# A change to a kernel

A Trainium2 kernel in raw Bass. Each change is traced through the code before it is run; then its result is given, and at the end why.

## The inputs

The reference program's inputs, by name, type and shape:

~~~text
L0_attn_a_x: float32 [16, 256, 128]
L0_attn_a_Wq: float32 [128, 128]
L0_attn_a_bq: float32 [128]
L0_attn_a_Wk: float32 [128, 128]
L0_attn_a_bk: float32 [128]
L0_attn_a_Wv: float32 [128, 128]
L0_attn_a_bv: float32 [128]
L0_attn_a_Wp: float32 [128, 128]
L0_attn_a_bp: float32 [128]
L0_attn_b_Wq: float32 [128, 128]
L0_attn_b_bq: float32 [128]
L0_attn_b_Wk: float32 [128, 128]
L0_attn_b_bk: float32 [128]
L0_attn_b_Wv: float32 [128, 128]
L0_attn_b_bv: float32 [128]
L0_attn_b_Wo: float32 [128, 128]
L0_attn_b_bo: float32 [128]
L0_attn_b_rel_emb: float32 [257, 8]
L0_ffn_gate_weight: float32 [8, 128]
L0_ffn_w1: float32 [8, 512, 128]
L0_ffn_b1: float32 [8, 512]
L0_ffn_w2: float32 [8, 128, 512]
L0_ffn_b2: float32 [8, 128]
~~~

## The kernel

This version passes the check below. Parts that the changes do not touch are left out, as marked.

~~~python
from contextlib import ExitStack
import concourse.bass as bass
from concourse import mybir
F32 = mybir.dt.float32
F16 = mybir.dt.float16
I32 = mybir.dt.int32
ALU = mybir.AluOpType
ACT = mybir.ActivationFunctionType
AX = mybir.AxisListType
P = 128
B, T, D = 16, 256, 128
NT = B * T
TILES = NT // P
HEADS, DH = 16, 8
G = 4
SLOTS = HEADS // G
KH = T // P
NB = 2
PAIRS = B // NB
GT = NB * T
QH = T // 2
QCOLS = NB * HEADS * QH
EXPERTS, HID = 8, 512
HC = HID // P
BLOCKS = NT // 512
GATED = 4 * 128 * 6
EPS = 1e-5
REL = 2 * T - 1
REL_MAX = 128
MROW = 24
MSCALE = 256.0
SCALE = float(DH) ** -0.5
ONE = 2
BLK = 10
class Setup:
    def __init__(self, sem):
        self.x = sem("x")
        self.consts = sem("consts")
        self.weights = sem("weights")
        self.alpha = sem("alpha")
        self.sign = sem("sign")
        self.binar = sem("binar")
        self.tr = sem("tr")
        self.evac = sem("evac")
        self.split = sem("split")
        self.ready = sem("ready")
        self.ones = sem("ones")
# ... lines 48 to 57 left out
        self.high = sem("high")
        self.low = sem("low")
        self.logit = sem("logit")
        self.logit_out = sem("logit_out")
class Attention:
    def __init__(self, sem):
        self.bias = sem("bias")
        self.proj = sem("proj")
        self.evac = sem("evac")
        self.t16 = sem("t16")
        self.split = sem("split")
        self.qm = sem("qm")
        self.v = sem("v")
        self.v_out = sem("v_out")
        self.e = sem("e")
        self.e_high = sem("e_high")
        self.e_low = sem("e_low")
        self.s1 = sem("s1")
        self.s1_used = sem("s1_used")
# ... lines 77 to 93 left out
    def __init__(self, sem):
        self.cnt = sem("cnt")
        self.tot = sem("tot")
        self.step = sem("step")
        self.gate = sem("gate")
# ... lines 99 to 103 left out
        self.gst = sem("gst")
# ... lines 105 to 110 left out
        self.gated = sem("gated")
# ... lines 112 to 115 left out
def network(nc, x, wa, wb, bias_a, bias_b, bv_a, bv_b, bp_a, bp_b, rel, masks, ident, gate, w1, b1, w2, b2, out):
    with ExitStack() as ctx:
        def sb(name, shape, dt):
            return ctx.enter_context(nc.sbuf_tensor(name, shape, dt))
# ... lines 120 to 127 left out
        mask = sb("mask", [P, 2], F32)
# ... lines 129 to 131 left out
        qkb = [sb(f"qkb{n}", [P, 2 * SLOTS], F32) for n in "ab"]
# ... lines 133 to 140 left out
        gt32 = sb("gt32", [P, EXPERTS], F32)
        b1s = sb("b1s", [P, EXPERTS * HC], F32)
        b2s = sb("b2s", [EXPERTS, D], F32)
        share = sb("share", [P, 16384], F16)
        w1h, w1l, w2h, w2l = (share[:, 4096 * n:4096 * n + 4096] for n in range(4))
        qm = [share[:, 8192 * n:8192 * n + 8192] for n in range(2)]
        ks = [sb(f"ks{n}", [P, SLOTS * GT], F16) for n in range(2)]
        qs = sb("qs", [P, SLOTS * GT], F16)
        x32 = sb("x32", [P, 4, 512], F32)
        t16 = sb("t16", [P, 2, 512], F16)
        vp = [sb(f"vp{n}", [P, NB * KH * HEADS * 32], F32) for n in range(2)]
        pt = sb("pt", [P, 4, KH * G * QH], F32)
        rmax = sb("rmax", [P, KH, P], F32)
        r2 = sb("r2", [P, P], F32)
        m3 = sb("m3", [P, 32], F32)
        m3h = sb("m3h", [P, 32], F16)
        osb = sb("osb", [P, SLOTS * QH], F32)
        rden = sb("rden", [P, HEADS], F32)
        asb = sb("asb", [P, P], F32)
        ats = sb("ats", [P, P], F32)
        lg = sb("lg", [P, TILES * EXPERTS], F32)
        cnt = sb("cnt", [P, 3], F16)
        tv = sb("tv", [P, 8], F32)
        ti = sb("ti", [P, 11], I32)
        flags = sb("flags", [P, 3], F32)
        big = sb("big", [P, 32768], F16)
# ... lines 167 to 180 left out
        gst = big[:, 20480:20544].bitcast(F32)
        gtt = big[0:EXPERTS, 20544:21568].bitcast(F32)
        xn = big[:, 28672:30720].bitcast(F32).rearrange("p (a b) -> p a b", a=2)
        zt = big[:, 31232:31744].bitcast(F32)
        junk = [big[:, 31744 + 256 * n:32000 + 256 * n] for n in range(3)]
        ps = ctx.enter_context(nc.psum_tensor("ps", [P, 8, 512], F32))
        def region(u):
            return ps[:, 2 + u % 3, :]
        def sem(phase):
            return lambda name: ctx.enter_context(nc.semaphore(f"{phase}_{name}"))
        su = Setup(sem("setup"))
        LN = [LayerNorm(sem(f"ln{n}")) for n in range(4)]
        AT = [Attention(sem(f"attn{n}")) for n in "ab"]
        TH = [Threshold(sem(f"thr{n}")) for n in range(2)]
        FF = [Experts(sem(f"ffn{n}")) for n in range(2)]
        out_done = ctx.enter_context(nc.semaphore("out_done"))
        block = ctx.enter_context(nc.Block())
        def heads(cols, b, slot):
            return cols.rearrange("p (g b s q) -> p g b s q", g=G, b=NB, s=SLOTS)[:, :, b, slot, :]
        def since(eng, sem, n):
            if not isinstance(n, int) or n > 0:
                eng.wait_ge(sem, n)
        @block.sync
        def _(sp):
# ... lines 205 to 214 left out
            for a in range(2):
# ... lines 216 to 227 left out
                if a == 1:
                    sp.wait_ge(s.s2, 32 * PAIRS)
                    for dst, src in ((raw1, w1), (raw2, w2)):
                        sp.dma_start(dst, src).then_inc(FF[1].raw, 16)
            sp.wait_ge(FF[1].gated, ONE + BLOCKS * EXPERTS)
            for n in range(4):
                sp.dma_start(out[:, 1024 * n:1024 * n + 1024], xs[:, 1024 * n:1024 * n + 1024]).then_inc(out_done, 16)
            sp.wait_ge(out_done, 64)
        QUERIES = range(4)
        KEYS_VALUES = range(4, 10)
        def beside(p, qh, projections, rel_on):
            t, pn = 2 * p + qh + 1, p + 1 + qh
            return [("relative", k, t) for k in range(16)] * rel_on + [("first", k, t) for k in range(16)] \
                + [("maxima", 0, t)] + [("project", k, pn) for k in projections]
        def before(rel_on):
            return [("project", k, 0) for k in range(10)] + [("project", k, 1) for k in QUERIES] \
                + beside(0, -1, [], rel_on)
        def portion(v, part, items, projections):
            n = len(items) - len(projections) - 1
            if v < 6:
                c = 2 * v + part
                return range(n * c // 12, n * (c + 1) // 12 + (c == 11))
            return range(n + 1 + len(projections) * (v - 6) // 2, n + 1 + len(projections) * (v - 5) // 2) if part else []
        def bank(n):
            return ps[:, (0, 1, 5)[n % 3], :]
        def pe_setup(pe):
            pe.wait_ge(su.consts, 176)
            pe.wait_ge(su.weights, 48)
            for k in range(2 * BLK):
                raw = rawa if k < BLK else rawb
                if k == 0:
                    pe.wait_ge(su.binar, 1)
                if k >= 2:
                    pe.wait_ge(su.evac, k - 1)
                kk = k % BLK
                nc.tensor.transpose(ps[:, k % 2, 0:P], raw[:, kk * P:kk * P + P], ident32[:]).then_inc(su.tr, 1)
        def groups(first, rest):
            return [(first, 0), (first, 1)], [(rest, 0), (first, 2), (rest, 1), (first, 3)], [(rest, 6), (rest, 7)]
        def pe_ln(pe, s, logits):
            def transposes(n, j):
                pe.wait_ge(s.normed, n + 1)
                pe.wait_ge(s.normed2, n + 1)
                since(pe, s.low, n - 1)
                for t in range(4):
                    m = nc.tensor.transpose(ps[:, j, t * P:t * P + P], xn[:, j, t * P:t * P + P], ident32[:])
                m.then_inc(s.tr, 1)
            def scores(n, j):
                if not logits:
                    return
                pe.wait_ge(s.low, n + 1)
                for t in range(4):
                    c = (n * 4 + t) * P
                    o = ps[:, 2, bass.ds((n * 4 + t) * EXPERTS, EXPERTS)]
                    nc.tensor.matmul(o, xh[:, bass.ds(c, P)], gth[:], start=True, stop=False)
                    nc.tensor.matmul(o, xh[:, bass.ds(c, P)], gtl[:], start=False, stop=False)
                    m = nc.tensor.matmul(o, xl[:, bass.ds(c, P)], gth[:], start=False, stop=True)
                m.then_inc(s.logit, 1)
# ... lines 285 to 292 left out
        def pe_attn(pe, a):
            s = AT[a]
            rel_on = a == 1
            def left(kind, k, x):
                if kind == "relative":
                    pe.wait_ge(s.e_low, 16 * x + k + 1)
                elif kind == "first":
                    pe.wait_ge(s.s1_used, 16 * x + k + 1)
                elif kind == "maxima":
                    pe.wait_ge(s.m3, x + 1)
                elif k < 8:
                    pe.wait_ge(s.evac, 8 * x + k + 1)
                else:
                    pe.wait_ge(s.v_out, 4 * x + 2 * (k - 7))
# ... lines 307 to 322 left out
            def relative(o, u, p, par, qh):
                kh, qc = u // 8, u % 8
                if u == 0:
                    pe.wait_ge(s.qm, 8 * p + 4 * qh + 4)
                cols = qm[par][:, qh * QCOLS:(qh + 1) * QCOLS]
                for j in range(16):
                    q = qc * 16 + j
                    w0 = T - 1 - (qh * QH + q) + kh * P
                    m = nc.tensor.matmul(o[:, j * 32:j * 32 + 32], relh[:, w0:w0 + P],
                                         cols[:, q:q + (NB * HEADS - 1) * QH + 1:QH], start=True, stop=True)
                m.then_inc(s.e, 1)
            def scores(o, b, slot, kh, par, qh, low):
                o = o.rearrange("p (g q) -> p g q", g=G)
                kcol = slot * GT + b * T + kh * P
                m = nc.tensor.matmul(o, ks[par][:, kcol:kcol + P],
                                     heads(qm[par][:, qh * QCOLS:(qh + 1) * QCOLS], b, slot), start=True, stop=not rel_on)
                if rel_on:
                    e = slice(kh * QCOLS, (kh + 1) * QCOLS)
                    m = nc.tensor.matmul(o, ident16[:], heads(eh[qh][:, e], b, slot), start=False, stop=not low)
                    if low:
                        m = nc.tensor.matmul(o, ident16[:], heads(el[qh][:, e], b, slot), start=False, stop=True)
                return m
            def first_pass(o, w, p, par, qh):
                b, slot, kh = w // 8, w // 2 % 4, w % 2
                if w == 0:
                    pe.wait_ge(s.split, 8 * (p + 1))
                    pe.wait_ge(s.qm, 8 * p + 4 * qh + 4)
                    if rel_on:
                        pe.wait_ge(s.e_high, 16 * (2 * p + qh + 1))
                scores(o, b, slot, kh, par, qh, False).then_inc(s.s1, 1)
            def max_transpose(o, t):
                pe.wait_ge(s.r2, t + 1)
                nc.tensor.transpose(o[:, 0:P], r2[:], ident32[:]).then_inc(s.rt, 1)
            def work(items, n, p, par, qh):
                if n >= 3:
                    left(*items[n - 3])
                kind, k, x = items[n]
                if kind == "project":
                    prep(bank(n), k, x)
                elif kind == "relative":
                    relative(bank(n), k, p, par, qh)
                elif kind == "first":
                    first_pass(bank(n), k, p, par, qh)
                else:
                    max_transpose(bank(n), x)
# ... lines 368 to 393 left out
            def out_transpose(n):
                pe.wait_ge(s.o_copy, n + 1)
                since(pe, s.x_new, n)
                for slot in range(SLOTS):
                    m = nc.tensor.transpose(ps[:, 7, slot * QH:slot * QH + QH], osb[:, slot * QH:slot * QH + QH],
                                            ident32[:])
                m.then_inc(s.ot, 1)
            def back_transpose(n):
                pe.wait_ge(s.a, n + 1)
                nc.tensor.transpose(ps[:, 7, 0:P], asb[:], ident32[:]).then_inc(s.at, 1)
            def project(n):
                pe.wait_ge(s.at_copy, n + 1)
                nc.tensor.matmul(ps[:, 7, 0:P], ats[:], wpt[a][:], start=True, stop=True).then_inc(s.pp, 1)
            def step(p, par, qh, projections, first=False, ahead=True):
                t = 2 * p + qh
                pn, parn, qn = (p, par, 1) if qh == 0 else (p + 1, 1 - par, 0)
                items = beside(p, qh, projections, rel_on)
                for v in range(8):
                    second_pass(v, t, par, qh)
                    if v == 0 and ahead:
                        if qh == 0:
                            pe.wait_ge(s.evac, 8 * PAIRS if isinstance(p, int) and p == PAIRS - 1 else 8 * p + 12)
                        else:
                            pe.wait_ge(s.v_out, 4 * (p + 2))
                    for part in range(2):
                        if part == 0 and not first:
                            if v == 0:
                                pv(7, t - 1, p if qh else p - 1, par if qh else 1 - par)
                            if v == 1:
                                out_transpose(2 * t - 1)
                            if v == 2:
                                back_transpose(2 * t - 1)
                            if v == 3:
                                project(2 * t - 1)
                        if part == 0 and v == 5:
                            out_transpose(2 * t)
                        if part == 1 and v:
                            pv(v - 1, t, p, par)
                        if part == 1 and v == 6:
                            back_transpose(2 * t)
                        if part == 1 and v == 7:
                            project(2 * t)
                        for n in portion(v, part, items, projections) if ahead else []:
                            work(items, n, pn, parn, qn)
            pe.wait_ge(LN[2 * a].low, 8)
            items = before(rel_on)
            for n in range(len(items)):
# ... lines 441 to 455 left out
        def pe_threshold(pe, s):
            pe.wait_ge(s.cnt, 1)
            nc.tensor.matmul(ps[:, 6, 0:1], ones16[:], cnt[:, 0:1], start=True, stop=True).then_inc(s.tot, 1)
            with pe.Fori(0, 15) as i:
                pe.wait_ge(s.cnt, 3 * i + 4)
                nc.tensor.matmul(ps[:, 6, 0:3], ones16[:], cnt[:], start=True, stop=True).then_inc(s.tot, 1)
            pe.wait_ge(s.cnt, 47)
            nc.tensor.matmul(ps[:, 6, 0:1], ones16[:], cnt[:, 0:1], start=True, stop=True).then_inc(s.tot, 1)
        def pe_ffn(pe, s, ln):
            def up(i, e):
                for c in range(HC):
                    n = HC * (EXPERTS * i + e) + c
                    since(pe, s.gelu, ONE + n - HC + 1)
                    w = slice(e * HID + c * P, e * HID + c * P + P)
                    tok = bass.ds(i * 512, 512)
                    nc.tensor.matmul(ps[:, c, :], w1h[:, w], xh[:, tok], start=True, stop=False)
                    nc.tensor.matmul(ps[:, c, :], w1h[:, w], xl[:, tok], start=False, stop=False)
                    nc.tensor.matmul(ps[:, c, :], w1l[:, w], xh[:, tok], start=False, stop=True).then_inc(s.mm1, 1)
            def down(i, e):
                n = EXPERTS * i + e
                hi, lo = ((hh, hl), (hh2, hl2))[e % 2]
                pe.wait_ge(s.low, ONE + HC * (n + 1))
                pe.wait_ge(s.high, HC * (n + 1))
                pe.wait_ge(s.gated, ONE + n - 1)
                for t in range(4):
                    for c in range(HC):
                        h = slice(c * 512 + t * P, c * 512 + t * P + P)
                        w = slice((e * HC + c) * P, (e * HC + c + 1) * P)
                        o = ps[:, 4 + e % 2, t * P:t * P + P]
                        nc.tensor.matmul(o, hi[:, h], w2h[:, w], start=c == 0, stop=False)
                        nc.tensor.matmul(o, hi[:, h], w2l[:, w], start=False, stop=False)
                        m = nc.tensor.matmul(o, lo[:, h], w2h[:, w], start=False, stop=c == HC - 1)
                m.then_inc(s.mm2, 1)
            def tokens(i, last):
                for e in range(1, EXPERTS + 1 - last):
                    up(i + e // EXPERTS, e % EXPERTS)
                    if e == 1:
                        pe.wait_ge(s.gst, i + 1)
                        pe.wait_ge(s.b2_used, ONE + i)
                        for t in range(4):
                            m = nc.tensor.transpose(ps[0:EXPERTS, 6, t * P:t * P + P],
                                                    gst[:, t * EXPERTS:(t + 1) * EXPERTS], ident32[:])
                        m.then_inc(s.gT, 1)
                    if e == 2:
                        pe.wait_ge(s.gTs, i + 1)
                        for t in range(4):
                            m = nc.tensor.matmul(ps[:, 7, t * P:t * P + P], gtt[:, t * P:t * P + P], b2s[:],
                                                 start=True, stop=True)
                        m.then_inc(s.b2, 1)
                    down(i, e - 1)
            pe.wait_ge(ln.low, 8)
            pe.wait_ge(ln.logit_out, 1)
            pe.wait_ge(s.w_high, 2)
# ... lines 509 to 515 left out
        def _(pe):
# ... lines 517 to 528 left out
            pe_ffn(pe, FF[1], LN[3])
        def act_ln(act, s):
            def normalise(n, j):
                since(act, s.tr, n - 1)
                for t in range(2, 4):
                    k = n * 4 + t
                    m = nc.scalar.activation(xn[:, j, t * P:t * P + P], xs[:, bass.ds(k * P, P)], ACT.Identity,
                                             bias=lnv[:, 3, bass.ds(k, 1)], scale=lnv[:, 7, bass.ds(k, 1)])
                m.then_inc(s.normed2, 1)
            def high(n, j):
                act.wait_ge(s.tr, n + 1)
                nc.scalar.activation(xh[:, bass.ds(n * 512, 512)], ps[:, j, :], ACT.Copy).then_inc(s.high, 1)
            act.wait_ge(s.col, 1)
            nc.scalar.activation(lnv[:, 3, :], lnv[:, 2, :], ACT.Sqrt).then_inc(s.sqrt, 1)
            act.wait_ge(s.cols, 1)
            begin, loop, end = groups(normalise, high)
            for stage, n in begin:
                stage(n, n % 2)
            with act.Fori(0, 3) as i:
                for stage, n in loop:
                    stage(2 * i + n, n % 2)
            for stage, n in end:
                stage(n, n % 2)
        def act_attn(act, a):
            s = AT[a]
            rel_on = a == 1
            def evacuate(o, k, p):
                act.wait_ge(s.proj, 8 * p + k + 1)
                since(act, s.split, 8 * p + k - 3)
                nc.scalar.activation(x32[:, k % 4, :], o, ACT.Identity, bias=qkb[a][:, k:k + 1])\
                  .then_inc(s.evac, 1)
            def relative_high(o, u, t, qh):
                kh, qc = u // 8, u % 8
                act.wait_ge(s.e, 16 * t + u + 1)
                if u == 0:
                    since(act, s.s2, 16 * (t - 1))
                src = o.rearrange("p (q n) -> p n q", q=16)
                dst = eh[qh][:, kh * QCOLS:(kh + 1) * QCOLS].rearrange("p (n q) -> p n q", q=QH)[
                    :, :, qc * 16:qc * 16 + 16]
                nc.scalar.activation(dst, src, ACT.Copy).then_inc(s.e_high, 1)
            def work(items, n, qh):
                kind, k, x = items[n]
                if kind == "project" and k < 8:
                    evacuate(bank(n), k, x)
                elif kind == "relative":
                    relative_high(bank(n), k, x, qh)
            def exponential(v, t):
                since(act, s.pv, 8 * t + v - 3)
                for kh in range(KH):
                    u = KH * v + kh
                    act.wait_ge(s.s2, 16 * t + u + 1)
                    nc.scalar.activation(pt[:, v % 4, 512 * kh:512 * kh + 512], region(u), ACT.Exp, scale=SCALE)\
                       .then_inc(s.exp, 1)
            def out_copy(n):
                act.wait_ge(s.pv, 4 * (n + 1))
                since(act, s.ot, n)
                nc.scalar.activation(osb[:], ps[:, 6, :], ACT.Copy).then_inc(s.o_copy, 1)
            def back_copy(n):
                act.wait_ge(s.at, n + 1)
                nc.scalar.activation(ats[:], ps[:, 7, 0:P], ACT.Copy).then_inc(s.at_copy, 1)
            def step(p, par, qh, projections, first=False, ahead=True):
                t = 2 * p + qh
                items = beside(p, qh, projections, rel_on)
                for v in range(8):
                    exponential(v, t)
                    if not first:
                        if v == 0:
                            out_copy(2 * t - 1)
                        if v == 2:
                            back_copy(2 * t - 1)
                    for part in range(2):
                        if part == 1 and v == 4:
                            out_copy(2 * t)
                        if part == 1 and v == 6:
                            back_copy(2 * t)
                        for n in portion(v, part, items, projections) if ahead else []:
                            work(items, n, 1 - qh)
# ... lines 606 to 618 left out
            back_copy(4 * PAIRS - 1)
        def act_ffn(act, s):
            def gelu(i, e):
                for c in range(HC):
                    n = HC * (EXPERTS * i + e) + c
                    act.wait_ge(s.mm1, n + 1)
                    since(act, s.low, ONE + n - HC + 1)
                    nc.scalar.activation(h32[:, c * 512:c * 512 + 512], ps[:, c, :], ACT.Gelu_apprx_tanh,
                                         bias=b1s[:, e * HC + c:e * HC + c + 1]).then_inc(s.gelu, 1)
            gelu(0, 0)
            with act.Fori(0, BLOCKS - 1) as i:
                for e in range(1, EXPERTS + 1):
                    gelu(i + e // EXPERTS, e % EXPERTS)
            for e in range(1, EXPERTS):
                gelu(BLOCKS - 1, e)
        @block.scalar
        def _(act):
            act.wait_ge(su.weights, 48)
            act.wait_ge(su.ones, 5)
            nc.scalar.activation(sg, rawa, ACT.Sign).then_inc(su.sign, 1)
            for n in range(4):
                if n % 2:
                    act.wait_ge(FF[n // 2].raw, 32)
                    act.wait_ge(AT[n // 2].s2, 32 * PAIRS)
                    nc.scalar.activation(w1h, raw1, ACT.Copy).then_inc(FF[n // 2].w_high, 1)
                    nc.scalar.activation(w2h, raw2, ACT.Copy).then_inc(FF[n // 2].w_high, 1)
                act_ln(act, LN[n])
                if n % 2 == 0:
                    act_attn(act, n // 2)
                else:
                    act_ffn(act, FF[n // 2])
        def dve_setup(v):
            nc.vector.memset(vp[0][:], 0.0).then_inc(su.ones, 1)
            nc.vector.memset(vp[1][:], 0.0).then_inc(su.ones, 1)
            nc.vector.memset(ones16[:], 1.0).then_inc(su.ones, 1)
            v.wait_ge(su.ones, 3)
# ... lines 655 to 661 left out
            v.wait_ge(su.alpha, 2)
            nc.vector.tensor_scalar(alpha[:], alpha[:], 1.0 / D, None, ALU.mult).then_inc(su.alpha, 1)
            v.wait_ge(su.sign, 1)
            v.wait_ge(su.alpha, 3)
            nc.vector.tensor_tensor(sg, sg, rawa, ALU.subtract).then_inc(su.alpha, 1)
            v.wait_ge(su.alpha, 4)
            nc.vector.tensor_tensor(rawa, rawa, sg, ALU.add).then_inc(su.alpha, 1)
            v.wait_ge(su.alpha, 5)
            blocks = rawa.rearrange("p (n c) -> p n c", c=P)
# ... lines 671 to 693 left out
            nc.vector.scalar_tensor_tensor(out=relh[:], in0=tmp16[:, 0:REL], scalar=mask[:, 1:2], in1=rawr,
                                           op0=ALU.mult, op1=ALU.add).then_inc(su.split, 1)
        def statistics(k, s):
            nc.vector.bn_stats(stats[:, bass.ds(k, 1), :].rearrange("p a b -> p (a b)"), xs[:, bass.ds(k * P, P)])\
              .then_inc(s.stats, 1)
# ... lines 699 to 701 left out
            def link(m):
                n[0] += 1
                m.then_inc(s.rstd, 1)
                v.wait_ge(s.rstd, n[0])
# ... lines 706 to 724 left out
            def normalise(n, j):
                since(v, s.tr, n - 1)
                for t in range(2):
                    k = n * 4 + t
                    m = nc.vector.tensor_scalar(xn[:, j, t * P:t * P + P], xs[:, bass.ds(k * P, P)],
                                                lnv[:, 0, bass.ds(k, 1)], lnv[:, 7, bass.ds(k, 1)],
                                                ALU.subtract, ALU.mult)
                m.then_inc(s.normed, 1)
            def low(n, j):
                v.wait_ge(s.high, n + 1)
                nc.vector.tensor_tensor(xl[:, bass.ds(n * 512, 512)], ps[:, j, :], xh[:, bass.ds(n * 512, 512)],
                                        ALU.subtract).then_inc(s.low, 1)
# ... lines 737 to 747 left out
        def dve_attn(v, a):
            s = AT[a]
            rel_on = a == 1
            def prep(o, k, p, par):
                if k < 8:
                    if k == 0:
                        since(v, s.qm, 8 * p)
                    if k == 4:
                        since(v, s.s2, 32 * (p - 1))
                    v.wait_ge(s.evac, 8 * p + k + 1)
                    nc.vector.tensor_copy(t16[:, k % 2, :], x32[:, k % 4, :]).then_inc(s.t16, 1)
                    dst, c = (qs, 0) if k < SLOTS else (ks[par], 1)
                    v.wait_ge(s.t16, 8 * p + k + 1)
                    nc.vector.scalar_tensor_tensor(out=dst[:, (k % SLOTS) * GT:(k % SLOTS + 1) * GT],
                                                   in0=t16[:, k % 2, :], scalar=mask[:, c:c + 1], in1=x32[:, k % 4, :],
                                                   op0=ALU.mult, op1=ALU.add).then_inc(s.split, 1)
                else:
                    v.wait_ge(s.v, 2 * p + k - 7)
                    if k == 8:
                        since(v, s.pv, 16 * (p - 1))
                    for j in range(2):
                        t = 2 * (k - 8) + j
                        nc.vector.tensor_tensor(
                            vp[par][:, t * 512:t * 512 + 512].rearrange("p (n c) -> p n c", c=32)[:, :, 0:DH],
                            o[:, j * P:j * P + P].rearrange("p (n c) -> p n c", c=DH),
                            bv[a][:].rearrange("p (n c) -> p n c", c=DH), ALU.add).then_inc(s.v_out, 1)
            def relative_low(o, u, t, qh):
                kh, qc = u // 8, u % 8
                v.wait_ge(s.e_high, 16 * t + u + 1)
                src = o.rearrange("p (q n) -> p n q", q=16)
                hi, lo = (e[qh][:, kh * QCOLS:(kh + 1) * QCOLS].rearrange("p (n q) -> p n q", q=QH)[
                    :, :, qc * 16:qc * 16 + 16] for e in (eh, el))
                nc.vector.tensor_tensor(lo, src, hi, ALU.subtract).then_inc(s.e_low, 1)
            def reduce(o, w, t):
                b, slot, kh = w // 8, w // 2 % 4, w % 2
                v.wait_ge(s.s1, 16 * t + w + 1)
                dst = rmax[:, kh, :].rearrange("p (g b s q) -> p g b s q", g=G, b=NB, s=SLOTS)[:, :, b, slot, :]
                nc.vector.tensor_reduce(dst, o.rearrange("p (g q k) -> p g q k", g=G, k=32), AX.X, ALU.max,
                                        apply_transpose=True).then_inc(s.s1_used, 1)
                if w == 15:
                    v.wait_ge(s.s1_used, 16 * (t + 1))
                    nc.vector.tensor_tensor(r2[:], rmax[:, 0, :], rmax[:, 1, :], ALU.max).then_inc(s.r2, 1)
            def maxima(o, t):
                v.wait_ge(s.rt, t + 1)
                nc.vector.tensor_reduce(m3[:], o[:, 0:P].rearrange("p (k q) -> p q k", k=4), AX.X, ALU.max)\
                  .then_inc(s.m3, 1)
                v.wait_ge(s.m3, t + 1)
                nc.vector.tensor_scalar(m3h[:], m3[:], -1.0 / MSCALE, None, ALU.mult).then_inc(s.m3h, 1)
            def work(items, n, par, qh):
                kind, k, x = items[n]
                if kind == "project":
                    prep(bank(n), k, x, par)
                elif kind == "relative":
                    relative_low(bank(n), k, x, qh)
                elif kind == "first":
                    reduce(bank(n), k, x)
                else:
                    maxima(bank(n), x)
            def normalise(n):
                v.wait_ge(s.ot, n + 1)
                o = ps[:, 7, :].rearrange("p (h c) -> p h c", c=32)
                nc.vector.reciprocal(rden[:].unsqueeze(2), o[:, :, DH:DH + 1]).then_inc(s.rden, 1)
                v.wait_ge(s.rden, n + 1)
                nc.vector.tensor_tensor(asb[:].rearrange("p (h c) -> p h c", c=DH), o[:, :, 0:DH],
                                        rden[:].unsqueeze(2).broadcast_to([P, HEADS, DH]), ALU.mult).then_inc(s.a, 1)
            def residual(n, tile):
                v.wait_ge(s.pp, n + 1)
                xc = xs[:, bass.ds(tile * P, P)]
                nc.vector.tensor_tensor(xc, xc, ps[:, 7, 0:P], ALU.add).then_inc(s.x_new, 1)
            def after(n, tile):
                v.wait_ge(s.x_new, n + 1)
                statistics(tile, LN[2 * a + 1])
            def step(p, par, qh, projections, first=False, ahead=True):
                t = 2 * p + qh
                items = beside(p, qh, projections, rel_on)
                for c in range(8):
                    if not first:
                        if c == 1:
                            normalise(2 * t - 1)
                        if c == 3:
                            residual(2 * t - 1, 4 * (p if qh else p - 1) + 2 + (1 - qh))
                        if c in (0, 4):
                            after(2 * t - 2 + c // 4, 4 * (p if qh else p - 1) + c // 2 + (1 - qh))
                    if c == 5:
                        normalise(2 * t)
                    for part in range(2):
                        for n in portion(c, part, items, projections) if ahead else []:
                            work(items, n, par if qh else 1 - par, 1 - qh)
                    if c == 7:
                        residual(2 * t, 4 * p + qh)
            items = before(rel_on)
            for n in range(len(items)):
                work(items, n, n // 10 % 2 if items[n][0] == "project" else 0, 0)
            v.wait_ge(s.bias, 4)
            step(0, 0, 0, KEYS_VALUES, first=True)
            with v.Fori(0, PAIRS // 2 - 1) as i:
                for par in range(2):
                    step(2 * i + par, par, 1, QUERIES)
                    step(2 * i + par + 1, 1 - par, 0, KEYS_VALUES)
            last = PAIRS - 2
            step(last, 0, 1, [])
            step(last + 1, 1, 0, [])
# ... lines 850 to 854 left out
        def dve_threshold(v, s):
            n = [0]
            def link(m):
                n[0] += 1
                m.then_inc(s.step, 1)
                v.wait_ge(s.step, n[0])
# ... lines 861 to 864 left out
            total = NT * EXPERTS
            nc.vector.tensor_scalar(junk[0], lg[:], 0.0, 0.0, ALU.is_lt, ALU.add, accum_out=cnt[:, 0:1]).then_inc(s.cnt, 1)
            v.wait_ge(s.tot, 1)
            link(nc.vector.tensor_scalar(neg, ps[:, 6, 0:1], float(GATED), None, ALU.is_ge))
            link(nc.vector.tensor_scalar(sgn, neg, -2.0, 1.0, ALU.mult, ALU.add))
            link(nc.vector.tensor_scalar(need, neg, float(2 * GATED - total - 1), float(total - GATED + 1),
                                         ALU.mult, ALU.add))
            link(nc.vector.tensor_scalar(zt, lg[:], sgn, None, ALU.mult))
            link(nc.vector.memset(have, 0))
            for k in range(3):
                link(nc.vector.memset(tv[:, 5 + k:6 + k], float((k + 1) * 2 ** 29)))
            link(nc.vector.tensor_copy(cand, digits))
            base = n[0]
            with v.Fori(0, 15) as i:
                v.wait_ge(s.step, base + 7 * i)
                for k in range(3):
                    nc.vector.tensor_scalar(junk[k], zt, cand[:, k:k + 1].bitcast(F32), 0.0, ALU.is_ge, ALU.add,
                                            accum_out=cnt[:, k:k + 1]).then_inc(s.cnt, 1)
                nc.vector.tensor_scalar(place, digits, 0.25, None, ALU.mult).then_inc(s.step, 1)
                v.wait_ge(s.step, base + 7 * i + 1)
                nc.vector.tensor_tensor(nxt, place, have.broadcast_to([P, 3]), ALU.bitwise_or).then_inc(s.step, 1)
                v.wait_ge(s.tot, i + 2)
                nc.vector.tensor_scalar(flags[:], ps[:, 6, 0:3], need, 0.0, ALU.is_ge, ALU.add, accum_out=reached)\
                  .then_inc(s.step, 1)
                v.wait_ge(s.step, base + 7 * i + 3)
                nc.vector.tensor_scalar(got, reached, digits[:, 0:1], None, ALU.mult).then_inc(s.step, 1)
                v.wait_ge(s.step, base + 7 * i + 4)
                nc.vector.tensor_tensor(cand, nxt, got.broadcast_to([P, 3]), ALU.bitwise_or).then_inc(s.step, 1)
                nc.vector.tensor_tensor(have, have, got, ALU.bitwise_or).then_inc(s.step, 1)
                nc.vector.tensor_scalar(digits, digits, 0.25, None, ALU.mult).then_inc(s.step, 1)
            n[0] = base + 7 * 15
            v.wait_ge(s.step, n[0])
            nc.vector.tensor_scalar(junk[0], zt, cand[:, 1:2].bitcast(F32), 0.0, ALU.is_ge, ALU.add,
                                    accum_out=cnt[:, 0:1]).then_inc(s.cnt, 1)
            v.wait_ge(s.tot, 17)
            link(nc.vector.tensor_scalar(got, ps[:, 6, 0:1], need, None, ALU.is_ge))
            link(nc.vector.tensor_tensor(have, have, got, ALU.bitwise_or))
            link(nc.vector.tensor_scalar(kth, have.bitcast(F32), sgn, None, ALU.mult))
            nc.vector.scalar_tensor_tensor(out=lg[:], in0=lg[:], scalar=kth, in1=lg[:], op0=ALU.is_ge, op1=ALU.mult)\
              .then_inc(s.gate, 1)
            v.wait_ge(s.gate, 1)
        def dve_ffn(v, s, ln):
            def split(i, e):
                n = EXPERTS * i + e
                hi, lo = ((hh, hl), (hh2, hl2))[e % 2]
                v.wait_ge(s.mm2, ONE + n - 1)
                for c in range(HC):
                    v.wait_ge(s.high, HC * n + c + 1)
                    w = slice(c * 512, c * 512 + 512)
                    nc.vector.tensor_tensor(lo[:, w], h32[:, w], hi[:, w], ALU.subtract).then_inc(s.low, 1)
            def gated(i, e):
                v.wait_ge(s.mm2, ONE + EXPERTS * i + e + 1)
                v.wait_ge(s.gated, ONE + EXPERTS * i + e)
                if e == 2:
                    v.wait_ge(s.b2_used, ONE + i + 1)
                for t in range(4):
                    xc = xs[:, bass.ds(i * 512 + t * P, P)]
                    m = nc.vector.scalar_tensor_tensor(out=xc, in0=ps[:, 4 + e % 2, t * P:t * P + P],
                                                       scalar=gst[:, t * EXPERTS + e:t * EXPERTS + e + 1], in1=xc,
                                                       op0=ALU.mult, op1=ALU.add)
                m.then_inc(s.gated, 1)
                if e == EXPERTS - 1 and ln:
                    v.wait_ge(s.gated, ONE + EXPERTS * (i + 1))
                    for t in range(4):
                        statistics(4 * i + t, ln)
            def tokens(i, last):
                v.wait_ge(s.gated, ONE + EXPERTS * i)
                nc.vector.tensor_copy(gst, lg[:, bass.ds(i * 32, 32)]).then_inc(s.gst, 1)
                for e in range(1, EXPERTS + 1 - last):
                    split(i + e // EXPERTS, e % EXPERTS)
                    if e == 1:
                        v.wait_ge(s.gst, i + 1)
                        v.wait_ge(s.gT, i + 1)
                        nc.vector.tensor_copy(gtt, ps[0:EXPERTS, 6, :]).then_inc(s.gTs, 1)
                    gated(i, e - 1)
                    if e == 2:
                        v.wait_ge(s.b2, i + 1)
                        v.wait_ge(s.gated, ONE + EXPERTS * i + 2)
                        xc = xs[:, bass.ds(i * 512, 512)]
                        nc.vector.tensor_tensor(xc, xc, ps[:, 7, :], ALU.add).then_inc(s.b2_used, 1)
            split(0, 0)
            with v.Fori(0, BLOCKS - 1) as i:
                tokens(i, False)
            tokens(BLOCKS - 1, True)
            gated(BLOCKS - 1, EXPERTS - 1)
        @block.vector
        def _(v):
# ... lines 952 to 959 left out
            dve_ln(v, LN[1], True)
            v.wait_ge(LN[1].logit_out, 1)
            dve_threshold(v, TH[0])
            dve_ffn(v, FF[0], LN[2])
            v.wait_ge(FF[0].gated, ONE + BLOCKS * EXPERTS)
            dve_ln(v, LN[2], False)
            dve_attn(v, 1)
            v.wait_ge(AT[1].x_new, TILES)
            dve_ln(v, LN[3], True)
            v.wait_ge(LN[3].logit_out, 1)
            dve_threshold(v, TH[1])
            dve_ffn(v, FF[1], None)
        @block.gpsimd
        def _(pool):
            nc.gpsimd.memset(zero32[:], 0.0).then_inc(su.ready, 1)
            nc.gpsimd.memset(zero16[:], 0.0).then_inc(su.ready, 1)
            for a in range(2):
                s = AT[a]
                if a:
                    pool.wait_ge(FF[0].mm2, ONE + BLOCKS * EXPERTS)
                nc.gpsimd.memset(share[:], 0.0).then_inc(su.ready, 1)
                pool.wait_ge(su.ready, 3 + a)
# ... lines 982 to 995 left out
                blocks(0, 0)
                pool.wait_ge(LN[2 * a].normed, 8)
                pool.wait_ge(LN[2 * a].normed2, 8)
                pool.wait_ge(s.qm, 8)
                for n in range(4):
                    xc = xs[:, 1024 * n:1024 * n + 1024].rearrange("p (t c) -> p t c", c=P)
                    nc.gpsimd.tensor_tensor(xc, xc, bp[a][:].unsqueeze(1).broadcast_to([P, 8, P]), ALU.add)\
                      .then_inc(s.bias, 1)
                pool.wait_ge(s.bias, 4)
                blocks(1, 1)
                with pool.Fori(1, PAIRS // 2) as i:
# ... lines 1007 to 1012 left out
                with pool.Fori(0, BLOCKS) as i:
                    for e in range(EXPERTS):
                        n = EXPERTS * i + e
                        hi = (hh, hh2)[e % 2]
                        pool.wait_ge(f.mm2, ONE + n - 1)
                        for c in range(HC):
                            w = slice(c * 512, c * 512 + 512)
                            pool.wait_ge(f.gelu, ONE + HC * n + c + 1)
                            nc.gpsimd.tensor_tensor(hi[:, w], h32[:, w], zero32[:].broadcast_to([P, 512]), ALU.add)\
                              .then_inc(f.high, 1)
def kernel(**inputs):
# ... lines 1024 to 1027 left out
    def heads_rows(w):
        n = w.shape[1]
        r = w.reshape(SLOTS, G, DH, n)
        z = np.zeros((SLOTS, G, DH, n), w.dtype)
        return np.concatenate([r, r, r, z], axis=2).reshape(SLOTS, P, n).transpose(1, 0, 2)
    def weights(pre, last):
        q, k, v, p = (g[f"{pre}_W{n}"] for n in ("q", "k", "v", last))
        blocks = [heads_rows(q), heads_rows(k), v[:, None, :], p[:, None, :]]
        return np.ascontiguousarray(np.concatenate(blocks, axis=1).reshape(P, BLK * P))
    def qk_bias(pre):
        q = heads_rows(g[f"{pre}_bq"][:, None])[:, :, 0]
        k = heads_rows(g[f"{pre}_bk"][:, None])[:, :, 0].copy()
        k[MROW::32, :] = MSCALE
        return np.ascontiguousarray(np.concatenate([q, k], axis=1))
# ... lines 1042 to 1045 left out
    rel = np.tile(np.concatenate([rel, rel, rel, np.zeros_like(rel)], axis=0), (G, 1))
    arrays = {
# ... lines 1048 to 1050 left out
        "bv_a": np.tile(g["L0_attn_a_bv"][None, :], (P, 1)), "bv_b": np.tile(g["L0_attn_b_bv"][None, :], (P, 1)),
        "bp_a": np.tile(g["L0_attn_a_bp"][None, :], (P, 1)), "bp_b": np.tile(g["L0_attn_b_bo"][None, :], (P, 1)),
# ... lines 1053 to 1061 left out
    for name in list(arrays):
        arrays[name] = np.ascontiguousarray(arrays[name])
        args.append(nc.dram_tensor(name, arrays[name].shape, F32, kind="ExternalInput").ap())
    args.append(nc.dram_tensor("out", (P, NT), F32, kind="ExternalOutput").ap())
# ... lines 1066 to 1070 left out
~~~

## The check

Each version is built for the chip and then run in the instruction-level simulator with its race detector on. The run must end, and the outputs must be finite and agree with the reference within bounds. A version can fail by a data race, a semaphore race, a deadlock, NaN or inf, wrong values, a read of memory that it has not written, or a refusal by the build. The simulator fills memory that was never written with NaN and refuses most reads of bytes that still belong to an earlier tile.

## Change 1, to the kernel above

~~~diff
--- before.py
+++ after.py
@@ -64,7 +64,6 @@
         self.bias = sem("bias")
         self.proj = sem("proj")
         self.evac = sem("evac")
-        self.t16 = sem("t16")
         self.split = sem("split")
         self.qm = sem("qm")
         self.v = sem("v")
@@ -147,7 +146,7 @@
         ks = [sb(f"ks{n}", [P, SLOTS * GT], F16) for n in range(2)]
         qs = sb("qs", [P, SLOTS * GT], F16)
         x32 = sb("x32", [P, 4, 512], F32)
-        t16 = sb("t16", [P, 2, 512], F16)
+        t16 = sb("t16", [P, 4, 512], F16)
         vp = [sb(f"vp{n}", [P, NB * KH * HEADS * 32], F32) for n in range(2)]
         pt = sb("pt", [P, 4, KH * G * QH], F32)
         rmax = sb("rmax", [P, KH, P], F32)
@@ -240,8 +239,7 @@
             return [("relative", k, t) for k in range(16)] * rel_on + [("first", k, t) for k in range(16)] \
                 + [("maxima", 0, t)] + [("project", k, pn) for k in projections]
         def before(rel_on):
-            return [("project", k, 0) for k in range(10)] + [("project", k, 1) for k in QUERIES] \
-                + beside(0, -1, [], rel_on)
+            return [("project", k, 0) for k in range(10)] + beside(0, -1, [], rel_on) + [("project", k, 1) for k in QUERIES]
         def portion(v, part, items, projections):
             n = len(items) - len(projections) - 1
             if v < 6:
@@ -489,14 +487,14 @@
             def tokens(i, last):
                 for e in range(1, EXPERTS + 1 - last):
                     up(i + e // EXPERTS, e % EXPERTS)
-                    if e == 1:
+                    if e == 2:
                         pe.wait_ge(s.gst, i + 1)
                         pe.wait_ge(s.b2_used, ONE + i)
                         for t in range(4):
                             m = nc.tensor.transpose(ps[0:EXPERTS, 6, t * P:t * P + P],
                                                     gst[:, t * EXPERTS:(t + 1) * EXPERTS], ident32[:])
                         m.then_inc(s.gT, 1)
-                    if e == 2:
+                    if e == 3:
                         pe.wait_ge(s.gTs, i + 1)
                         for t in range(4):
                             m = nc.tensor.matmul(ps[:, 7, t * P:t * P + P], gtt[:, t * P:t * P + P], b2s[:],
@@ -555,6 +553,7 @@
             def evacuate(o, k, p):
                 act.wait_ge(s.proj, 8 * p + k + 1)
                 since(act, s.split, 8 * p + k - 3)
+                nc.scalar.activation(t16[:, k % 4, :], o, ACT.Identity, bias=qkb[a][:, k:k + 1])
                 nc.scalar.activation(x32[:, k % 4, :], o, ACT.Identity, bias=qkb[a][:, k:k + 1])\
                   .then_inc(s.evac, 1)
             def relative_high(o, u, t, qh):
@@ -637,12 +636,12 @@
             act.wait_ge(su.ones, 5)
             nc.scalar.activation(sg, rawa, ACT.Sign).then_inc(su.sign, 1)
             for n in range(4):
+                act_ln(act, LN[n])
                 if n % 2:
                     act.wait_ge(FF[n // 2].raw, 32)
                     act.wait_ge(AT[n // 2].s2, 32 * PAIRS)
                     nc.scalar.activation(w1h, raw1, ACT.Copy).then_inc(FF[n // 2].w_high, 1)
                     nc.scalar.activation(w2h, raw2, ACT.Copy).then_inc(FF[n // 2].w_high, 1)
-                act_ln(act, LN[n])
                 if n % 2 == 0:
                     act_attn(act, n // 2)
                 else:
@@ -755,11 +754,9 @@
                     if k == 4:
                         since(v, s.s2, 32 * (p - 1))
                     v.wait_ge(s.evac, 8 * p + k + 1)
-                    nc.vector.tensor_copy(t16[:, k % 2, :], x32[:, k % 4, :]).then_inc(s.t16, 1)
                     dst, c = (qs, 0) if k < SLOTS else (ks[par], 1)
-                    v.wait_ge(s.t16, 8 * p + k + 1)
                     nc.vector.scalar_tensor_tensor(out=dst[:, (k % SLOTS) * GT:(k % SLOTS + 1) * GT],
-                                                   in0=t16[:, k % 2, :], scalar=mask[:, c:c + 1], in1=x32[:, k % 4, :],
+                                                   in0=t16[:, k % 4, :], scalar=mask[:, c:c + 1], in1=x32[:, k % 4, :],
                                                    op0=ALU.mult, op1=ALU.add).then_inc(s.split, 1)
                 else:
                     v.wait_ge(s.v, 2 * p + k - 7)
@@ -837,7 +834,7 @@
                         residual(2 * t, 4 * p + qh)
             items = before(rel_on)
             for n in range(len(items)):
-                work(items, n, n // 10 % 2 if items[n][0] == "project" else 0, 0)
+                work(items, n, items[n][2], 0)
             v.wait_ge(s.bias, 4)
             step(0, 0, 0, KEYS_VALUES, first=True)
             with v.Fori(0, PAIRS // 2 - 1) as i:
@@ -915,7 +912,7 @@
             def gated(i, e):
                 v.wait_ge(s.mm2, ONE + EXPERTS * i + e + 1)
                 v.wait_ge(s.gated, ONE + EXPERTS * i + e)
-                if e == 2:
+                if e == 3:
                     v.wait_ge(s.b2_used, ONE + i + 1)
                 for t in range(4):
                     xc = xs[:, bass.ds(i * 512 + t * P, P)]
@@ -932,14 +929,14 @@
                 nc.vector.tensor_copy(gst, lg[:, bass.ds(i * 32, 32)]).then_inc(s.gst, 1)
                 for e in range(1, EXPERTS + 1 - last):
                     split(i + e // EXPERTS, e % EXPERTS)
-                    if e == 1:
+                    if e == 2:
                         v.wait_ge(s.gst, i + 1)
                         v.wait_ge(s.gT, i + 1)
                         nc.vector.tensor_copy(gtt, ps[0:EXPERTS, 6, :]).then_inc(s.gTs, 1)
                     gated(i, e - 1)
-                    if e == 2:
+                    if e == 3:
                         v.wait_ge(s.b2, i + 1)
-                        v.wait_ge(s.gated, ONE + EXPERTS * i + 2)
+                        v.wait_ge(s.gated, ONE + EXPERTS * i + 3)
                         xc = xs[:, bass.ds(i * 512, 512)]
                         nc.vector.tensor_tensor(xc, xc, ps[:, 7, :], ALU.add).then_inc(s.b2_used, 1)
             split(0, 0)
~~~

### Trace

**Step 1, the hunks.**
- `Attention.t16` semaphore removed.
- Buffer `t16` goes from 2 to 4 slots, adding 2048 bytes per partition.
- `before` moves the four `("project", k, 1)` items behind `beside(0, -1, [], rel_on)`. Item numbers change, and so do the banks 0, 1, 5.
- `pe_ffn.tokens`: gate transposes (bank 6) move to e == 2, and the b2 matmul (bank 7) to e == 3.
- `evacuate`: a new ACT write of `t16[:, k % 4, :]` without an increment.
- ACT main: `act_ln` moves ahead of the raw/s2 waits and the `w1h`/`w2h` copies.
- `prep` (DVE): copy and t16 wait removed, slot becomes k % 4.
- DVE before-loop: parity becomes `items[n][2]`.
- DVE `gated`/`tokens`: the b2_used wait, the `gtt` copy and the b2 add each move by one expert, and the gated threshold goes from +2 to +3.

**Step 2, who fills t16 and who frees it.** Is slot k % 4 written before DVE reads it? `prep` waits `s.evac, 8 * p + k + 1`. The increment hangs on the x32 activation, issued right after the t16 one. ScalarE is a strict FIFO by the Trainium skill's PSUM page, and an engine-attached increment fires on instruction completion. That speaks of the second activation, so completion of the first rests on in-order execution in one pipe. The two writes do not depend on each other. `act_ln.normalise` relies on the same property: two activations for t = 2 and 3, one increment, and PE reads both. Its neighbours show no same-engine dependency either: both activations read bank `o` and `qkb`.

Overwrite: `since(act, s.split, 8 * p + k - 3)` stands before both activations. For p=0, k=4 it is split ≥ 1, so item 0 has been consumed from slot 0. For k=7 it is split ≥ 4, slot 3. For p=1, k=0 it is split ≥ 5, so k=4, the last user of slot 0, is done. For p=1, k=3 it is 8. With only two slots this would break; four match x32. Closed by the split wait.

**Step 3, values and legality.** t16 is now fp16(o + bias) straight from fp32 internals; before, it was fp16 of the fp32 x32. Both round the same fp32 result once. A PSUM read with an fp16 SBUF write is allowed for ScalarE. The bank: where `left` is called, PE overwrites it only after `left` sees evac, which follows both reads.

**Step 4, space.** The growth is 2 KiB. Declarations in lines 120 to 140 are left out, so the total cannot be formed; the visible ones (`big` 65536, `share` 32768, `vp` 16384, `pt` 16384 and smaller) leave room but do not settle it. This stays as a residual doubt.

**Step 5, before() for a = 0.** Items 0 to 9 project p=0, 10 to 25 are first, 26 is maxima, 27 to 30 project k=0..3 of p=1. Item 10 uses bank 1 and waits `left(items[7])`, evac 8. Item 11 waits v_out 2, item 12 v_out 4, item 13 s1_used 1. Item 27 waits s1_used for first k=14, item 29 waits m3 ≥ 1, and item 30 waits evac 9. Each wait names the reader of the bank being reused. For a = 1, relative items take 10 to 25, maxima is 42 and projects are 43 to 46, with the same pattern.

Hand-over to step 0, whose items 0 to 2 call no `left`: the wait at v == 0 is `8*p+12` = 12, which is exactly the last project (p=1, k=3). ACT is in order, so the last three items are all evacuated, and maxima is covered by item 29. This is also the steady order: step (p-1, 1) ends with QUERIES of p+1, and 8(p+1)+4 = 8p+12.

**Step 6, can the new order deadlock?** First pass w=0 needs split 8 and qm 4. Split 8 comes from p=0 preps, now entirely earlier on DVE. DVE prep of p=1, k=0 waits qm 8. Pool's `blocks(0, 0)` body is left out, but in the old order qm 8 was required on DVE before any relative, first or maxima work, so it does not need them. ACT's evacuation of p=1, k=0..3 needs split 5 to 8, present. PE item 30 waits evac 9, available. Nothing loops. The before-loops of PE and ACT (lines 441 to 455, 606 to 618) are left out.

DVE parity: `items[n][2]` gives 0 for p=0, 0 for relative/first/maxima (t = 0) and 1 for p=1. The old expression gave the same. For k < 4 the destination is `qs` in any case, guarded by qm 8.

**Step 7, ACT reorder.** Does `act_ln` now run before something the s2 wait protected? LN[3] writes `xn` in `big`, where the attention's `eh`/`el` may lie. The last `exponential` call has t = 15, v = 7 and waits s2 ≥ 16·15+16 = 256 = 32·PAIRS on the same ACT stream. The removed-ahead wait was therefore already met. DVE's normalise follows x_new = TILES, hence all of PE's projects.

Could the raw DMA land on xn? The definitions of raw1/raw2 are left out. Under the old order DVE's normalise had no printed wait on raw either. The copies into `share` still follow s2 and now come later, so no reader of qm is exposed.

Deadlock: does LN progress need w_high? The printed consumer is PE, `pe.wait_ge(s.w_high, 2)` in `pe_ffn`, after `pe_ln`. Printed lines of `dve_ln` and `act_ln` contain no such wait, and the low-half split is in lines left out. On the printed lines ACT finishes LN, then copies, then PE starts.

**Step 8, FFN, i = 0.** DVE copies gst (gst 1). At e=1 PE does up(0,1), down(0,0); DVE does split(0,1), gated(0,0). At e=2 PE does up(0,2), waits gst 1 and b2_used ONE, transposes, gT 1, down(0,1). DVE does split(0,2), needing gelu/high of (0,2), which come from up(0,2), issued before the transposes. It then waits gT 1, copies gtt, gTs 1, and runs gated(0,1), leaving gated = ONE+2. At e=3 PE does up(0,3), waits gTs 1, writes bank 7, b2 1, then down(0,2). DVE does split(0,3), gated(0,2) giving ONE+3, waits b2 1 and ONE+3, adds, b2_used = ONE+1. At e=4 gated(0,3) waits b2_used ONE+1: met, and it orders the xs read-modify-write.

Middle trip i = 3: gated base ONE+24, after gated(3,2) it is ONE+27 = ONE+8·3+3. The last trip runs e = 1..7, which includes 2, 3 and 4. No cycle appears.

**Step 9, reuse across trips.** gst is rewritten after gated ONE+8(i+1), and by then DVE has also waited gT. gtt: DVE rewrites it after b2 of the former trip was waited for. Bank 6: PE waits b2_used ONE+i, which follows the gtt copy on DVE. Bank 7: the same wait, at e == 2, precedes the write at e == 3. The bank 6 totals of the threshold were read before DVE wrote gst. Collisions: `down` uses banks 4 and 5, `up` 0 to 3, and the DVE reads of 6 and 7 wait for gT and b2. The sum is only reordered by one addend.

**Step 10, weighing.** No fault was found on the printed lines. The riskiest new access is the ACT write to `t16[:, k % 4, :]`. Reuse is closed by `since(act, s.split, 8 * p + k - 3)` and visibility by evac on the following activation. What remains uncertain is the unformed space total and the unseen w_high users. The forecast is that the version passes.

Verdict before the run: it passes the check (chance of passing: 87 in 100).

### Result

The version failed with a data race.

~~~text
RaceCondition: Single-core race (core 0)
READ(big) without proper synchronization with prior op WRITE(big) which is DVE instruction #858, but this READ is only synchronized with DVE instructions through #857.
Prior Instruction I-14337 : DVE TensorCopy out=[dt.float32@big_set+10240:[[16384, 128], [1, 32]]] in=[dt.float32@lg_set:R[DVE_tmp_14342][[256, 128], [1, 32]]]  update:S[ffn0_gst]++1
Current Instruction I-14375 : DVE TensorScalarPtr out=[dt.float32@xs_set:R[DVE_tmp_14373][[4096, 128], [1, 128]]] in=[dt.float32@ps_set+2048:[[4096, 128], [1, 128]], dt.float32@big_set+10240:[[16384, 128], [1, 1]], dt.float32@xs_set:R[DVE_tmp_14373][[4096, 128], [1, 128]]] op0=AluOpType.mult reverse0=False op1=AluOpType.add reverse1=False apply_transpose=False is_tensor_scalar_addr=False is_scalar_tensor_tensor=True is_tensor_tensor_scan=False negate_second_output=False 
~~~

## Trying a fix

The prior op I-14337, DVE instruction #858, is the `tensor_copy` that fills `gst` at float32 offset 10240 of `big` and increments `ffn0_gst`. The current op I-14375 reads one column at that offset and bank 4 (`ps` offset 2048): it is `gated(i, 0)`, and its sync reaches only #857. Step 8 runs this call at e == 1. Change 1 moved `v.wait_ge(s.gst, i + 1)`, together with the `gtt` copy, from e == 1 to e == 2, behind that read. The `mm2` wait covers matmuls that no longer depend on `gst`, and the `gated` wait counts older adds. A repair must wait for the copy before `gated(i, 0)` in every trip. Putting only this wait back at e == 1 does that and keeps the later transposes. PE still waits `s.gst` before its transposes, and `gtt` and the b2 add keep their waits.

~~~diff
--- before.py
+++ after.py
@@ -930,6 +930,7 @@
                 for e in range(1, EXPERTS + 1 - last):
                     split(i + e // EXPERTS, e % EXPERTS)
+                    if e == 1:
+                        v.wait_ge(s.gst, i + 1)
                     if e == 2:
-                        v.wait_ge(s.gst, i + 1)
                         v.wait_ge(s.gT, i + 1)
                         nc.vector.tensor_copy(gtt, ps[0:EXPERTS, 6, :]).then_inc(s.gTs, 1)
~~~

The wait now stands between the copy and the first `gated` call of each trip, so all eight columns are covered. It cannot deadlock, since the copy's increment was issued earlier on DVE, and counts and space stay unchanged. The simulator reached the first feed-forward part, so attention a had already run. What could still be hidden is a fault in attention b's new order, which shares its visible waits, or in the later b2 add; both look closed. Chance of passing: 90 in 100.

The patched version passed the check.

The pass confirms that the missing `s.gst` wait was the fault and that no other one stops the check; the patched version was not run on a chip. It cures the fault and gives up only the later place of one wait. A wait directly after the `gst` copy would also do. The forecast's "all eight columns" is wrong: the copy fills 32 columns, of which one `gated` call reads four. No run tested the other hunks alone.

## Why change 1 failed

The deciding rule comes from the race message: issue order on DVE does not by itself order a read after an earlier DVE write, so the reader needs a wait that covers the write, or an explicit drain, before it. Before the change, DVE's own `s.gst` wait at `e == 1` stood ahead of `gated(i, 0)` and gave that order in each trip.

On a chip, four `split` subtractions stand in between, and the Trainium skill's VectorE page measured that one intervening DVE op removes the stale read. Harm is therefore unlikely, though that is a measurement and no guarantee (not run).

The trace in hindsight. Step 1 already lost the fact. It listed the `gtt` copy and the add as moving, but not the line `v.wait_ge(s.gst, i + 1)` that moves with them. Step 8 then wrote "DVE does split(0,1), gated(0,0)" just after "DVE copies gst (gst 1)", and went on to follow counts and look for a cycle. It did not ask what made `gst` visible to DVE itself. The kernel's own habit of waiting on its own increments, as in `link`, pointed to that question.

Step 9 examined the rewrite of `gst` and the reuse of `gtt`, but not the first read of `gst` after its write. The counts in steps 5, 7 and 8 hold on recount. The t16 access that step 10 ranked riskiest is left as it was in the patched version, which passed.

To carry over. When a semaphore wait moves to a later place in an engine's program, list every access that it ordered, including reads by the engine that wrote the buffer, and check that each one that now comes before the wait is ordered in some other way. A per-partition scalar operand such as `gst` counts as such a read.
